# A change to a kernel

A Trainium2 kernel in raw Bass. Each change is traced through the code before it is run; then its result is given, and at the end why.

## The inputs

From the reference program:

~~~python
kernel_name = 'mk_gps_d1_gnn_r8_305a37'
~~~

The reference program's inputs, by name, type and shape:

~~~text
x: float32 [12500, 256]
src: int32 [200000]
dst: int32 [200000]
L0_gnn_weight: float32 [256, 256]
L0_gnn_attn_l: float32 [4, 64]
L0_gnn_attn_r: float32 [4, 64]
L0_mix_Wq: float32 [256, 256]
L0_mix_Wk: float32 [256, 256]
L0_mix_Wv: float32 [256, 256]
L0_mix_Wm: float32 [256, 256]
L0_mix_W1: float32 [512, 512]
L0_mix_W2: float32 [512, 256]
L0_mix_g1: float32 [256]
L0_mix_b1: float32 [256]
L0_mix_g2: float32 [256]
L0_mix_b2: float32 [256]
L0_ffn_sW1: float32 [256, 256]
L0_ffn_sb1: float32 [256]
L0_ffn_sW2: float32 [256, 128]
L0_ffn_sb2: float32 [128]
L0_ffn_sW3: float32 [128, 256]
L0_ffn_sb3: float32 [256]
L0_ffn_eW1: float32 [4, 256, 128]
L0_ffn_eb1: float32 [4, 128]
L0_ffn_eW2: float32 [4, 128, 64]
L0_ffn_eb2: float32 [4, 64]
L0_ffn_eW3: float32 [4, 64, 256]
L0_ffn_eb3: float32 [4, 256]
L0_ffn_gW: float32 [256, 4]
L0_ffn_gb: float32 [4]
~~~

## The kernel

This version passes the check below. Parts that the changes do not touch are left out, as marked.

~~~python
from contextlib import ExitStack
import concourse.bass as bass
from concourse import mybir
F32 = mybir.dt.float32
F32R = mybir.dt.float32r
I32 = mybir.dt.int32
ALU = mybir.AluOpType
ACT = mybir.ActivationFunctionType
AXX = mybir.AxisListType.X
N_NODES = 12500
C = 256
HEADS, HEAD_CH = 4, 64
MIX_HEADS, MIX_CH = 8, 32
EXPERTS, TOPK = 4, 2
LN_EPS, ATT_EPS = 1e-5, 1e-6
P = 128
R = 125
T = 4
GR = R * T
NG = N_NODES // GR
CK = C // P
BANK = 512
XT_W = C + HEADS
XA_W = XT_W + HEADS
KX_W = C + 2
W_AT, W_TOTAL = {}, 0
for _name, _chunks, _cols in (("Wq", 2, 256), ("W1", 4, 512), ("W2", 4, 256), ("sW1", 2, 256), ("sW2", 2, 128),
                              ("sW3", 1, 256), ("eW1", 8, 128), ("eW2", 4, 128), ("eW3", 2, 256)):
    W_AT[_name] = (W_TOTAL, _cols)
    W_TOTAL += _chunks * _cols
SEMAPHORES = (
    "base", "den", "den_rows", "dx", "e1_lo", "e1_mm", "e1_relu", "e2_hi", "e2_lo", "e2_mm", "e2_relu", "e2g",
    "g_hi", "g_split", "gate_rows", "gates", "gath", "gb", "gnn", "gw", "h_lo", "h_mm", "h_relu", "hb_mm", "ident", "lg", "lg_mm", "lt_mm",
    "idx0", "idx1", "k_exp", "k_hi", "k_mm", "k_split", "kf", "kvT", "kv_mm", "kx", "kxT", "kxs", "kxt_mm", "mT",
    "mT_hi", "m_mm", "m_norm", "masks", "mt", "mv_m", "mv_x", "mv_x1", "mv_y", "mv_z", "out", "out_mm", "p1_act",
    "p1_dve", "p1_pe", "p1_pool", "q", "q_den", "q_exp", "q_min", "q_mm", "qz", "qz_hi", "rs_m", "rs_x", "rs_x1", "rs_y",
    "rs_z", "s1_lo", "s1_mm", "s1_relu", "s2_lo", "s2_mm", "s2_relu", "scaleT", "scale_t", "soft_exp", "soft_sub",
    "st0", "st1", "t", "tab0", "tab1", "tables", "top_exp", "w2", "w2_mean", "w_first", "w_hi", "w_later", "w_lo",
    "w_split1", "x0", "x1", "x1T", "x1T_hi", "x1t", "xT", "xT_hi", "x_norm", "x_split", "xmid", "xn1", "xr_hi",
    "xr_ones", "xt2", "xt_mm", "xts", "y", "y0", "y1", "zT", "z_hi", "z_norm", "zeroed", "zt",
)
FIRST_LOADS, LATER_LOADS = 4, 29
def gps_layer(nc, A):
    ctx = ExitStack()
    with ctx:
        def sb(name, shape, dt=F32, stack=ctx):
            return stack.enter_context(nc.sbuf_tensor(name, shape, dt))
        S = {name: ctx.enter_context(nc.semaphore("s_" + name)) for name in SEMAPHORES}
        def due(count):
            return not isinstance(count, int) or count > 0
        table_xt = nc.dram_tensor("table_xt", [N_NODES, XT_W], F32)
        table_al = nc.dram_tensor("table_al", [N_NODES, HEADS], F32)
        xt_rows = table_xt.ap().rearrange("(g p j) n -> g p j n", p=R, j=T)
        al_rows = table_al.ap().rearrange("(g p j) n -> g p j n", p=R, j=T)
        x_rows = A["x"].rearrange("(g p j) n -> g p j n", p=R, j=T)
        out_rows = A["out"].rearrange("(g p j) n -> g p j n", p=R, j=T)
        src_rows = A["src"][0:N_NODES].rearrange("(g p j) -> g p j", p=R, j=T)
        dst_rows = A["dst"][0:N_NODES].rearrange("(g p j) -> g p j", p=R, j=T)
        ident = sb("ident", [P, P])
        w_hi = sb("w_hi", [P, W_TOTAL], F32R)
        w_lo = sb("w_lo", [P, W_TOTAL], F32R)
        out_bias = sb("out_bias", [P, C], F32R)
        gate_sel = sb("gate_sel", [P, 2, P], F32R)
        gate_w = sb("gate_w", [P, CK, 2, P], F32R)
        ksum_h = sb("ksum_h", [P, CK, MIX_HEADS])
        den_sel = sb("den_sel", [P, CK, P], F32R)
        g_hi = sb("g_hi", [P, CK, C], F32R)
        g_lo = sb("g_lo", [P, CK, C], F32R)
        g2_bc = sb("g2_bc", [R, C])
        b2_bc = sb("b2_bc", [R, C])
        h_bias = sb("h_bias", [P, 4])
        s1_bias = sb("s1_bias", [P, 2])
# ... lines 73 to 87 left out
        LX, LM, LY, LZ = (0, 4), 1, 2, 3
# ... lines 89 to 97 left out
        qf = sb("qf", [P, CK, GR])
        idx = [sb(f"idx{n}", [R, 2, T], I32) for n in range(2)]
        ctx1 = ExitStack()
        w_raw = sb("w_raw", [P, W_TOTAL], stack=ctx1)
# ... lines 102 to 135 left out
        h_hi = sb("h_hi", [P, 4, GR], F32R)
        h_lo = sb("h_lo", [P, 4, GR], F32R)
        z_hi = sb("z_hi", [P, CK, GR], F32R)
        z_lo = sb("z_lo", [P, CK, GR], F32R)
# ... lines 140 to 156 left out
        top_hi = sb("top_hi", [R, T, EXPERTS], F32R)
        gnn = sb("gnn", [R, T, HEAD_CH])
        psum = ctx.enter_context(nc.psum_tensor("psum", [P, 8, BANK], F32))
        def colT(b, n=None):
            return psum[:, b, 0:GR] if n is None else psum[:, b:b + n, 0:GR]
        def rowt(b, j):
            return psum[0:R, b + j // 2, (j % 2) * C:(j % 2 + 1) * C]
        def rows4(b):
            return psum[0:R, b:b + 2, :].rearrange("p b (j n) -> p (b j) n", j=2)
        def wslice(t, name, chunk, lo=0, n=None):
            at, cols = W_AT[name]
            at += chunk * cols + lo
            return t[:, at:at + (cols if n is None else n)]
        def split_mm(pe, out, w, x, first, last):
            (wh, wl), (xh, xl) = w, x
            pe.matmul(out, wh, xh, start=first, stop=False)
            pe.matmul(out, wh, xl, start=False, stop=False)
            return pe.matmul(out, wl, xh, start=False, stop=last)
        block = ctx.enter_context(nc.Block())
        def steps(eng, step, first, last):
            turns = (last - first) // 2
            with eng.Fori(first, first + 2 * turns, 2) as i:
                step(i, first % 2)
                step(i + 1, (first + 1) % 2)
            for i in range(first + 2 * turns, last):
                step(i, i % 2)
        def dma16(v, par):
            return 16 * (v // 2 + 1) if isinstance(v, int) else 8 * (v - par) + 16
        def load_idx(sp, v, par):
            sp.dma_start(idx[par][:, 0, :], src_rows[v]).then_inc(S[f"idx{par}"], 16)
            sp.dma_start(idx[par][:, 1, :], dst_rows[v]).then_inc(S[f"idx{par}"], 16)
        def wr(name, chunks):
            at, cols = W_AT[name]
            return w_raw[:, at:at + chunks * cols].rearrange("p (c n) -> p c n", c=chunks)
        def rows_of(name):
            return A[name].rearrange("(c p) n -> p c n", p=P)
        def column(name):
            return A[name].rearrange("(c p) -> p c", p=P)
# ... lines 195 to 199 left out
        def enter_phase2(eng):
            eng.wait_ge(S["p1_pe"], 1)
            eng.wait_ge(S["p1_act"], 1)
            eng.wait_ge(S["p1_dve"], 1)
            eng.wait_ge(S["p1_pool"], 1)
            eng.wait_ge(S["tables"], 1)
        @block.sync
        def _(sp):
            def load_x(v, par, prefix):
                sp.dma_start(xb[par][:], x_rows[v]).then_inc(S[f"{prefix}{par}"], 16)
# ... lines 210 to 220 left out
            def load(to, of):
                sp.dma_start(to, of, allow_slow_non_contiguous=True).then_inc(S["w_later"], 16)
# ... lines 223 to 228 left out
            load(wr("eW1", 8), A["L0_ffn_eW1"].rearrange("e (c p) n -> p (e c) n", p=P))
            load(wr("eW3", 2), A["L0_ffn_eW3"].rearrange("e g n -> (e g) n").rearrange("(q p) n -> p q n", p=P))
            load(gw_raw[:], rows_of("L0_ffn_gW"))
            load(wv[:], rows_of("L0_mix_Wv"))
            load(wm[:], rows_of("L0_mix_Wm"))
            load(g1_col[:], column("L0_mix_g1"))
            load(b1_col[:], column("L0_mix_b1"))
            load(s1_bias[:], column("L0_ffn_sb1"))
            load(s2_bias[:], column("L0_ffn_sb2"))
            load(e1_bias[:], A["L0_ffn_eb1"].rearrange("e p -> p e"))
            load(e2_bias[:], A["L0_ffn_eb2"].rearrange("e g -> (e g)").rearrange("(q p) -> p q", p=P))
            load(g2_bc[:], A["L0_mix_g2"].partition_broadcast(R))
            load(b2_bc[:], A["L0_mix_b2"].partition_broadcast(R))
            for e in range(EXPERTS):
                load(ew2_halves[:, e, e % 2, :], A["L0_ffn_eW2"][e])
            for at in (0, 32, 64):
                load(ob_raw[at:at + EXPERTS, :], A["L0_ffn_eb3"])
                load(ob_raw[at + EXPERTS:at + EXPERTS + 1, :], A["L0_ffn_sb3"].rearrange("(o n) -> o n", o=1))
            def phase1(v, par):
                if not isinstance(v, int) or v + 3 < NG:
                    sp.wait_ge(S["xn1"], T * (v + 2))
                    load_x(v + 3, 1 - par, "x")
                elif v + 2 <= NG:
                    sp.wait_ge(S["xn1"], T * (v + 2))
                    load_x((v + 3) % 2, (v + 3) % 2, "y")
                    load_idx(sp, (v + 3) % 2, (v + 3) % 2)
                sp.wait_ge(S["xts"], 2 * (v + 1))
                sp.dma_start(xt_rows[v], xts[par][:, :, 0:XT_W]).then_inc(S[f"tab{par}"], 16)
                sp.dma_start(al_rows[v], xts[par][:, :, XT_W:XA_W]).then_inc(S[f"tab{par}"], 16)
            steps(sp, phase1, 0, NG - 5)
            for v in range(NG - 5, NG):
                phase1(v, v % 2)
            sp.wait_ge(S["tab0"], 32 * ((NG + 1) // 2))
            sp.wait_ge(S["tab1"], 32 * (NG // 2))
            sp.nop().then_inc(S["tables"], 1)
            enter_phase2(sp)
            sp.dma_start(gb_bc[:], A["L0_ffn_gb"].partition_broadcast(R)).then_inc(S["gw"], 16)
            def phase2(i, par, a=True, c=True, more=True):
                if a and more:
                    sp.wait_ge(S["gath"], 128 * (i + 1))
                    load_idx(sp, i + 2, par)
                if c:
                    if due(i - 1):
                        sp.wait_ge(S["out"], i - 1)
                    sp.dma_start(out_rows[i - 2], xmid[par][:]).then_inc(S[f"st{par}"], 16)
                if a and more:
                    sp.wait_ge(S["t"], i + 1)
                    load_x(i + 2, par, "y")
            phase2(0, 0, c=False)
            phase2(1, 1, c=False)
            steps(sp, phase2, 2, NG - 2)
            for i in range(NG - 2, NG + 2):
                phase2(i, i % 2, a=i < NG, more=False)
            sp.wait_ge(S["st0"], 16 * ((NG + 1) // 2))
            sp.wait_ge(S["st1"], 16 * (NG // 2))
        @block.tensor
        def _(pe):
            def transposes(src, b, done, norm=None, before=0):
                for j in range(T):
                    if norm is not None:
                        pe.wait_ge(S[norm], before + j + 1)
                    for c in range(CK):
                        last = pe.transpose(psum[:, b + c, j * R:(j + 1) * R], src[:, j, c * P:(c + 1) * P],
                                            ident[0:R, 0:R])
                last.then_inc(S[done], 1)
            def tile(t, c, j):
                return t[:, c, j * R:(j + 1) * R]
            def p1_transpose(v, par):
                if due(v):
                    pe.wait_ge(S["x1T"], v)
                transposes(xn1[par], 0, "x1t", "xn1", T * v)
            def p1_k(v, par):
                pe.wait_ge(S["x1T"], v + 1)
                if due(v):
                    pe.wait_ge(S["kf"], v)
                for j in range(T):
                    for c in range(CK):
                        last = split_mm(pe, rowt(2, j), (tile(x1T_hi[par], c, j), tile(x1T_lo[par], c, j)),
                                        (wk_hi[:, c, :], wk_lo[:, c, :]), c == 0, c == CK - 1)
                last.then_inc(S["k_mm"], 1)
            def p1_table(v, par, pair):
                if due(2 * v + pair):
                    pe.wait_ge(S["xts"], 2 * v + pair)
                for j in (2 * pair, 2 * pair + 1):
                    for c in range(CK):
                        last = split_mm(pe, psum[0:R, 4 + j % 2, 0:XA_W],
                                        (tile(x1T_hi[par], c, j), tile(x1T_lo[par], c, j)),
                                        (wx_hi[:, c, :], wx_lo[:, c, :]), c == 0, c == CK - 1)
                last.then_inc(S["xt_mm"], 1)
            def p1_kx(v, par, pair, first=False, last=False):
                if pair == 0:
                    pe.wait_ge(S["k_split"], v + 1)
                    pe.wait_ge(S["x_split"], v + 1)
                for j in (2 * pair, 2 * pair + 1):
                    for q in range(CK):
                        end = split_mm(pe, psum[:, 6 + q, 0:KX_W],
                                       (k_hi[par][:, j, q * P:(q + 1) * P], k_lo[par][:, j, q * P:(q + 1) * P]),
                                       (xr_hi[par][:, j, :], xr_lo[par][:, j, :]),
                                       first and j == 0, last and j == T - 1)
                if pair == 1:
                    end.then_inc(S["kx"], 1)
            def phase1(v, par, kx=True, more=True):
                p1_k(v, par)
                if more:
                    p1_transpose(v + 1, 1 - par)
                for pair in range(2):
                    p1_table(v, par, pair)
                    if kx:
                        p1_kx(v - 1, 1 - par, pair, first=isinstance(v, int) and v == 1)
            def hidden(name, chunk, o, b, x, n=CK):
                for c in range(n):
                    last = split_mm(pe, colT(b), (wslice(w_hi, name, chunk + c, o * P, P),
                                                  wslice(w_lo, name, chunk + c, o * P, P)),
                                    (x[0][:, c, :], x[1][:, c, :]), c == 0, c == n - 1)
                return last
            def p2_transpose_x(i):
                transposes(row_n, 2, "xt2", "x_norm", T * i)
            def p2_q(i):
                pe.wait_ge(S["xT"], i + 1)
                for q in range(CK):
                    last = hidden("Wq", 0, q, 6 + q, (xT_hi, xT_lo))
                last.then_inc(S["q_mm"], 1)
            def p2_den(i):
                pe.wait_ge(S["q"], i + 1)
                for j in range(T):
                    for q in range(CK):
                        last = pe.matmul(psum[0:R, 6, j * MIX_HEADS:(j + 1) * MIX_HEADS], tile(qf, q, j),
                                         ksum_h[:, q, :], start=q == 0, stop=q == CK - 1)
                last.then_inc(S["den"], 1)
            pe.wait_ge(S["ident"], 1)
            p1_transpose(0, 0)
            pe.wait_ge(S["w_split1"], 1)
            phase1(0, 0, kx=False)
            phase1(1, 1)
            steps(pe, phase1, 2, NG - 1)
            phase1(NG - 1, (NG - 1) % 2, more=False)
            pe.wait_ge(S["w_later"], 16 * LATER_LOADS)
            for o in range(4):
                for c in range(CK):
                    last = pe.matmul(psum[:, 0, o:o + 1], wslice(w_raw, "W1", 2 + c, o * P, P), b1_col[:, c:c + 1],
                                     start=c == 0, stop=c == CK - 1)
            last.then_inc(S["hb_mm"], 1)
            for pair in range(2):
                p1_kx(NG - 1, (NG - 1) % 2, pair, last=True)
# ... lines 373 to 375 left out
            for c in range(CK):
                for q in range(CK):
                    last = pe.transpose(psum[:, 4 + c, q * P:(q + 1) * P], kx[:, q, c * P:(c + 1) * P], ident[:])
            last.then_inc(S["kxt_mm"], 1)
            pe.wait_ge(S["kxT"], 1)
# ... lines 381 to 391 left out
            def w1_part(half, o, b, x):
                for c in range(CK):
                    k = 2 * half + c
                    last = split_mm(pe, colT(b), (wslice(w_hi, "W1", k, o * P, P), wslice(w_lo, "W1", k, o * P, P)),
                                    (x[0][:, c, :], x[1][:, c, :]), k == 0, k == 3)
                return last
            def w2_pair(i, pair, c):
                if pair == 0:
                    if due(2 * i):
                        pe.wait_ge(S["h_lo"], 2 * i)
                if c:
                    if pair == 1:
# ... lines 404 to 406 left out
                for j in (2 * pair, 2 * pair + 1):
                    for k in range(4):
                        last = split_mm(pe, rowt(0, j), (tile(h_hi, k, j), tile(h_lo, k, j)),
                                        (wslice(w_hi, "W2", k), wslice(w_lo, "W2", k)), k == 0, k == 3)
                last.then_inc(S["w2"], 1)
            def phase2(i, par, a=True, b=True, c=True, started=False):
                xT, mT, zT = (xT_hi, xT_lo), (mT_hi, mT_lo), (z_hi, z_lo)
                def transpose_scales():
                    if c:
                        if due(i - 1):
                            pe.wait_ge(S["gate_rows"], i - 1)
                    if a:
                        pe.wait_ge(S["den_rows"], i + 1)
                    elif b:
                        if due(4 * (i - 1) + 4):
                            pe.wait_ge(S["h_relu"], 4 * (i - 1) + 4)
                    for j in range(T):
                        last = pe.transpose(psum[:, 7, j * R:(j + 1) * R], scale_rows[:, j, :], ident[0:R, 0:R])
                    last.then_inc(S["scale_t"], 1)
                def logits_of_z():
                    for c in range(CK):
                        pe.matmul(colT(1), gate_w[:, c, 0, :], z_hi[:, c, :], start=c == 0, stop=False)
                        last = pe.matmul(colT(1), gate_w[:, c, 1, :], z_lo[:, c, :], start=False, stop=c == CK - 1)
                    return last
                def hidden_of_xn():
                    w1_part(0, 0, 4, xT)
                    w1_part(0, 1, 5, xT)
                if b:
# ... lines 435 to 441 left out
                    for o in range(2):
                        w1_part(1, o, 4 + o, mT).then_inc(S["h_mm"], 1)
                if c:
                    if not b:
# ... lines 446 to 448 left out
                if b:
                    for o in range(2, 4):
                        w1_part(1, o, 4 + o, mT).then_inc(S["h_mm"], 1)
                if a and not started:
                    if due(i - 2):
                        pe.wait_ge(S["out"], i - 2)
                    p2_transpose_x(i)
                if c:
                    if due(i - 1):
                        pe.wait_ge(S["zT"], i - 1)
                    if b:
                        if due(4 * (i - 1) + 2):
                            pe.wait_ge(S["h_relu"], 4 * (i - 1) + 2)
                    else:
                        if due(2 * (i - 2)):
                            pe.wait_ge(S["e2g"], 2 * (i - 2))
                    hidden("sW1", 0, 0, 5, zT).then_inc(S["s1_mm"], 1)
                    logits_of_z().then_inc(S["lg_mm"], 1)
                    hidden("sW1", 0, 1, 0, zT).then_inc(S["s1_mm"], 1)
                if a and not started:
                    if b:
                        if due(4 * (i - 1) + 4):
                            pe.wait_ge(S["h_relu"], 4 * (i - 1) + 4)
                    p2_q(i)
                if c:
                    if not a:
                        if due(i - 2):
                            pe.wait_ge(S["out"], i - 2)
                    pe.wait_ge(S["lg"], i - 1)
                    for e in range(EXPERTS):
                        if e == 2:
                            pe.wait_ge(S["s1_relu"], 2 * (i - 2) + 1)
                            for j in range(T):
                                last = pe.transpose(psum[0:R, 5, j * P:(j + 1) * P], logitsT[:, j * R:(j + 1) * R],
                                                    ident[:])
                            last.then_inc(S["lt_mm"], 1)
                        hidden("eW1", 2 * e, 0, 1 + e, zT).then_inc(S["e1_mm"], 1)
                if b and not c:
# ... lines 487 to 505 left out
                if c:
# ... lines 507 to 519 left out
                    for q in range(2):
                        last = pe.matmul(colT(4 + q), gate_sel[:, q, :], scaleT[:], start=True, stop=True)
                    last.then_inc(S["gb"], 1)
                if a:
                    if not c:
                        if b:
                            if due(4 * (i - 1) + 2):
                                pe.wait_ge(S["h_relu"], 4 * (i - 1) + 2)
                        hidden_of_xn()
                    pe.wait_ge(S["qz"], i + 1)
# ... lines 530 to 556 left out
            p2_den(0)
            pe.wait_ge(S["g_split"], 1)
            phase2(0, 0, b=False, c=False, started=True)
            phase2(1, 1, c=False)
# ... lines 561 to 565 left out
        def _(act):
            def normalize(out, src, which, done):
                for j in range(T):
                    act.activation(out[:, j, :], src(j), ACT.Identity, bias=nm[which][:, j:j + 1],
                                   scale=rs[which][:, j:j + 1]).then_inc(S[done], 1)
            def p1_norm(v, par):
                act.wait_ge(S["rs_x1"], v + 1)
                if due(v - 1):
                    act.wait_ge(S["x1t"], v - 1)
                if due(v - 1):
                    act.wait_ge(S["x_split"], v - 1)
                normalize(xn1[par], lambda j: xb[par][:, j, :], LX[par], "xn1")
            def p1_copyT(v, par):
                act.wait_ge(S["x1t"], v + 1)
                if due(2 * (v - 1)):
                    act.wait_ge(S["xt_mm"], 2 * (v - 1))
                act.activation(x1T_hi[par][:], colT(0, 2), ACT.Copy).then_inc(S["x1T_hi"], 1)
            def phase1(v, par, more=2):
                act.wait_ge(S["k_mm"], v + 1)
                if due(v):
                    act.wait_ge(S["k_split"], v)
                act.activation(kf[:], rows4(2), ACT.Exp).then_inc(S["k_exp"], 1)
                if more >= 1:
                    p1_copyT(v + 1, 1 - par)
                for pair in range(2):
                    act.wait_ge(S["xt_mm"], 2 * v + pair + 1)
                    if pair == 0:
                        if due(2 * dma16(v - 2, par)):
                            act.wait_ge(S[f"tab{par}"], 2 * dma16(v - 2, par))
                    act.activation(xts[par][:, 2 * pair:2 * pair + 2, :], psum[0:R, 4:6, 0:XA_W],
                                   ACT.Copy).then_inc(S["xts"], 1)
                if more >= 2:
                    p1_norm(v + 2, par)
# ... lines 599 to 618 left out
            def p2_norm_x(i, par):
                act.wait_ge(S["rs_x"], i + 1)
                normalize(row_n, lambda j: xb[par][:, j, :], LX[par], "x_norm")
            def p2_copy_xT(i):
                act.wait_ge(S["xt2"], i + 1)
                act.activation(xT_hi[:], colT(2, 2), ACT.Copy).then_inc(S["xT_hi"], 1)
            def p2_exp(i):
                act.wait_ge(S["q_min"], i + 1)
                act.activation(qf[:], qf[:], ACT.Exp).then_inc(S["q_exp"], 1)
# ... lines 628 to 633 left out
            act.activation(g_hi[:], psum[:, 5, :].rearrange("p (q n) -> p q n", q=CK),
                           ACT.Copy).then_inc(S["g_hi"], 1)
            act.drain().then_inc(S["p1_act"], 1)
            def relu_split(out, hi, b, bias, count, mm, done):
                if due(count):
                    act.wait_ge(S[mm], count)
                act.activation(out, colT(b), ACT.Relu, bias=bias)
                act.activation(hi, colT(b), ACT.Relu, bias=bias).then_inc(S[done], 1)
            def copy_scales(i):
                act.wait_ge(S["scale_t"], i + 1)
                act.activation(scaleT[:], colT(7), ACT.Copy).then_inc(S["scaleT"], 1)
            def soft_exp(i, a, c):
                act.wait_ge(S["soft_sub"], i + 1)
                part = soft[:, 0 if c else 1:2 if a else 1, :, :]
                act.activation(part, part, ACT.Exp).then_inc(S["soft_exp"], 1)
            def phase2(i, par, a=True, b=True, c=True, started=False):
# ... lines 650 to 685 left out
                if c:
                    if due(i - 2):
                        act.wait_ge(S["s2_lo"], i - 2)
                    for o in range(2):
                        relu_split(relu[2][:, o, :], s1_hi[:, o, :], 5 if o == 0 else 0, s1_bias[:, o:o + 1],
                                   2 * (i - 2) + o + 1, "s1_mm", "s1_relu")
                        if o == 0:
                            act.wait_ge(S["lg_mm"], i - 1)
                            act.activation(logitsT[:], colT(1), ACT.Copy).then_inc(S["lg"], 1)
                if a and not started:
                    p2_exp(i)
                if c:
                    for e in range(EXPERTS):
                        if e == 0:
                            if b:
                                act.wait_ge(S["h_lo"], 2 * (i - 1) + 1)
                            else:
                                act.wait_ge(S["e2_lo"], i - 2)
                        if e == 2:
                            if b:
                                act.wait_ge(S["h_lo"], 2 * (i - 1) + 2)
                            else:
                                act.wait_ge(S["e1_lo"], 2 * (i - 2))
# ... lines 709 to 712 left out
                    if due(i - 1):
                        act.wait_ge(S["gates"], i - 1)
                    act.activation(top_e[:], soft[:, 0, :, :], ACT.Exp).then_inc(S["top_exp"], 1)
                if a:
# ... lines 717 to 739 left out
                if a:
                    act.wait_ge(S["rs_m"], i + 1)
                    act.wait_ge(S["xt2"], i + 1)
                    normalize(row_n, lambda j: rowt(6, j), LM, "m_norm")
                if a and not c:
                    soft_exp(i, a, c)
            enter_phase2(act)
# ... lines 747 to 753 left out
        def _(dve):
            tt, ts, stt = dve.tensor_tensor, dve.tensor_scalar, dve.scalar_tensor_tensor
            def stats(which, tiles, src):
                for j in tiles:
                    dve.bn_stats(bn[which % 4][:, j, :], src(j))
            def aggregate(which, done):
                dve.drain()
                for j in range(T):
                    last = dve.bn_aggr(mv[which][:, j, :], bn[which % 4][:, j, :])
                last.then_inc(S[done], 1)
            def p1_stats(v, par):
                dve.drain()
                if due(dma16(v, par)):
                    dve.wait_ge(S[f"x{par}"], dma16(v, par))
                if due(v - 1):
                    dve.wait_ge(S["rs_x1"], v - 1)
                stats(LX[par], range(T), lambda j: xb[par][:, j, :])
                aggregate(LX[par], "mv_x1")
# ... lines 772 to 786 left out
            def p1_lowT(v, par):
                dve.wait_ge(S["x1T_hi"], v + 1)
                tt(x1T_lo[par][:], colT(0, 2), x1T_hi[par][:], ALU.subtract).then_inc(S["x1T"], 1)
            def phase1(v, par, more=2):
                if more >= 2:
                    p1_stats(v + 2, par)
                if due(v - 1):
                    dve.wait_ge(S["kx"], v - 1)
                dve.wait_ge(S["xn1"], T * (v + 1))
                if isinstance(v, int) and v < 2:
                    dve.wait_ge(S["xr_ones"], 1)
                dve.tensor_copy(xr_hi[par][:, :, 0:C], xn1[par][:]).then_inc(S["xr_hi"], 1)
                dve.wait_ge(S["k_exp"], v + 1)
                ts(kf[:], kf[:], 1.0, None, ALU.min)
                if more >= 1:
                    p1_lowT(v + 1, 1 - par)
                dve.drain()
                stt(kf[:], rows4(2), 1.0, kf[:], ALU.add, ALU.max).then_inc(S["kf"], 1)
                dve.drain()
                dve.tensor_copy(k_hi[par][:], kf[:]).then_inc(S["k_hi"], 1)
# ... lines 807 to 812 left out
            def small_constants():
# ... lines 814 to 819 left out
                for e in range(EXPERTS):
                    tt(gate_sel[:, e // 2, e % 2 * HEAD_CH:(e % 2 + 1) * HEAD_CH],
                       ident[:, e:e + 1].broadcast_to([P, HEAD_CH]),
                       ident[:, 32 + e:33 + e].broadcast_to([P, HEAD_CH]), ALU.add)
                per = MIX_HEADS // CK
                for h in range(MIX_HEADS):
                    tt(den_sel[:, h // per, h % per * MIX_CH:(h % per + 1) * MIX_CH],
                       ident[:, 8 + h:9 + h].broadcast_to([P, MIX_CH]),
                       ident[:, 40 + h:41 + h].broadcast_to([P, MIX_CH]), ALU.add)
                dve.wait_ge(S["zeroed"], 1)
                dve.tensor_copy(gate_w[:, :, 0, 0:EXPERTS], gw_raw[:])
# ... lines 831 to 842 left out
            def second_parts(n):
                dve.wait_ge(S["w_hi"], n + 1)
                lo, hi = plain_parts[n]
                tt(w_lo[:, lo:hi], w_raw[:, lo:hi], w_hi[:, lo:hi], ALU.subtract).then_inc(S["w_lo"], 1)
                if n == 1:
                    for k in range(4):
                        stt(wslice(w_lo, "W2", k), wslice(w_raw, "W2", k), w2_nmean[:, k:k + 1],
                            wslice(w_hi, "W2", k), ALU.add, ALU.subtract)
            def x_stats(v, par):
                if due(dma16(v, par)):
                    dve.wait_ge(S[f"y{par}"], dma16(v, par))
                if due(v - 1):
                    dve.wait_ge(S["rs_x"], v - 1)
                stats(LX[par], range(T), lambda j: xb[par][:, j, :])
                aggregate(LX[par], "mv_x")
            def p2_lowT(i):
                dve.wait_ge(S["xT_hi"], i + 1)
                tt(xT_lo[:], colT(2, 2), xT_hi[:], ALU.subtract).then_inc(S["xT"], 1)
            def p2_feature(i):
                dve.wait_ge(S["q_mm"], i + 1)
                if due(2 * i):
                    dve.wait_ge(S["qz_hi"], 2 * i)
                ts(qf[:], colT(6, 2), 0.0, None, ALU.min).then_inc(S["q_min"], 1)
                dve.wait_ge(S["q_exp"], i + 1)
                stt(qf[:], colT(6, 2), 0.0, qf[:], ALU.max, ALU.add).then_inc(S["q"], 1)
            for v in range(NG - 3, NG):
                if v == NG - 1:
                    dve.wait_ge(S["rs_x1"], NG)
                    x_stats(0, 0)
                phase1(v, v % 2, more=NG - 1 - v)
                if v == NG - 3:
                    small_constants()
                else:
                    second_parts(v - (NG - 3) - 1)
            second_parts(2)
            dve.wait_ge(S["kx"], NG)
            dve.tensor_copy(kx[:], psum[:, 6:8, 0:KX_W]).then_inc(S["kxs"], 1)
            for c in range(CK):
                stt(wslice(w_lo, "W1", 2 + c), wslice(w_raw, "W1", 2 + c), g1_col[:, c:c + 1],
                    wslice(w_hi, "W1", 2 + c), ALU.mult, ALU.subtract)
            p2_lowT(0)
            dve.wait_ge(S["hb_mm"], 1)
            dve.tensor_copy(h_bias[:], psum[:, 0, 0:4])
            dve.drain()
            per = MIX_HEADS // CK
            for q in range(CK):
                ts(ksum_h[:, q, q * per:(q + 1) * per], head_mask[:, 0:P:MIX_CH], kx[:, q, C:C + 1], None, ALU.mult)
            dve.wait_ge(S["kv_mm"], 1)
            for q in range(CK):
                last = tt(kvT[:, q, :], psum[:, 1, q * P:(q + 1) * P], head_mask[:], ALU.mult)
            last.then_inc(S["kvT"], 1)
            p2_feature(0)
            dve.wait_ge(S["g_hi"], 1)
            tt(g_lo[:], psum[:, 5, :].rearrange("p (q n) -> p q n", q=CK), g_hi[:],
               ALU.subtract).then_inc(S["g_split"], 1)
            dve.drain().then_inc(S["p1_dve"], 1)
            def soft_chain_in(i, par, a, c):
                if a:
                    dve.wait_ge(S["gath"], 128 * (i + 1))
                    tt(soft[:, 1, :, :], ag[par][:], xg[par][:, :, C:C + HEADS], ALU.add)
                    dve.drain()
                if c:
                    dve.wait_ge(S["lt_mm"], i - 1)
                    rows = psum[0:R, 5, :].rearrange("p (j n) -> p j n", j=T)
                    tt(soft[:, 0, :, :], rows[:, :, EXPERTS:2 * EXPERTS],
                       gb_bc[:].unsqueeze(1).broadcast_to([R, T, EXPERTS]), ALU.add)
                    dve.drain()
                    tt(soft[:, 0, :, :], rows[:, :, 0:EXPERTS], soft[:, 0, :, :], ALU.add)
                if a:
                    stt(soft[:, 1, :, :], soft[:, 1, :, :], 0.01, soft[:, 1, :, :], ALU.mult, ALU.max)
                s, m = soft_views(a, c)
                dve.drain()
                dve.reduce_max(m, s, AXX)
                dve.drain()
                tt(s, s, m.unsqueeze(3).broadcast_to(s.shape), ALU.subtract).then_inc(S["soft_sub"], 1)
            def soft_views(a, c):
                lo, hi = (0 if c else 1), (2 if a else 1)
                return soft[:, lo:hi, :, :], soft_s[:, lo:hi, :]
            def soft_chain_out(i, a, c):
                s, m = soft_views(a, c)
                dve.wait_ge(S["soft_exp"], i + 1)
                dve.reduce_sum(m, s, AXX)
                dve.drain()
                dve.reciprocal(m, m)
                dve.drain()
                last = tt(s, s, m.unsqueeze(3).broadcast_to(s.shape), ALU.mult)
                if c:
                    last.then_inc(S["gates"], 1)
                dve.drain()
            def compare(i):
                g = soft[:, 0, :, :]
                for n, op in enumerate((ALU.is_ge, ALU.is_gt)):
                    tt(cmpb[:, :, :, n, :], g.unsqueeze(2).broadcast_to([R, T, EXPERTS, EXPERTS]),
                       g.unsqueeze(3).broadcast_to([R, T, EXPERTS, EXPERTS]), op)
                dve.drain()
                cm = cmpb[:].rearrange("p t e n j -> p t (e n j)")
                tt(cm, cm, beats[:].rearrange("p e n j -> p (e n j)").unsqueeze(1).broadcast_to(
                    [R, T, 2 * EXPERTS * EXPERTS]), ALU.mult)
                dve.drain()
                dve.reduce_sum(rank[:], cmpb[:].rearrange("p t e n j -> p t e (n j)"), AXX)
            def top_weights(i):
# ... lines 944 to 958 left out
                for at in (0, 64):
                    dve.tensor_copy(scale_rows[:, :, at:at + EXPERTS], top_hi[:])
                tt(scale_rows[:, :, 32:32 + EXPERTS], top_e[:], top_hi[:], ALU.subtract).then_inc(S["gate_rows"], 1)
            def one_over_den(i):
                dve.wait_ge(S["den"], i + 1)
                ts(rden[:], psum[0:R, 6, 0:T * MIX_HEADS].rearrange("p (j h) -> p j h", j=T), ATT_EPS, None, ALU.add)
                dve.drain()
                dve.reciprocal(rden[:], rden[:])
                dve.drain()
                dve.tensor_copy(rden_hi[:], rden[:])
                dve.drain()
                dve.tensor_copy(scale_rows[:, :, 8:8 + MIX_HEADS], rden_hi[:])
                tt(scale_rows[:, :, 40:40 + MIX_HEADS], rden[:], rden_hi[:], ALU.subtract).then_inc(S["den_rows"], 1)
            def y_stats_end(i):
                if due(2 * i):
                    dve.wait_ge(S["w2"], 2 * i)
                stats(LY, (2, 3), lambda j: rowt(0, j))
                aggregate(LY, "mv_y")
            def residual(v, par, tiles):
                for j in tiles:
                    last = stt(base[:, j, :], xb[par][:, j, :], rs1[par][:, j:j + 1], b2_bc[:], ALU.mult, ALU.add)
                if T - 1 in tiles:
                    last.then_inc(S["t"], 1)
            def graph_layer(v, par):
# ... lines 983 to 985 left out
                for h in range(HEADS):
                    for j in range(T):
                        part = xg[par][:, j, h * HEAD_CH:(h + 1) * HEAD_CH]
                        al = soft[:, 1, j, h:h + 1]
                        if h == 0:
                            last = ts(gnn[:, j, :], part, al, nm[LX[par]][:, j:j + 1], ALU.mult, ALU.add)
                        else:
                            last = stt(gnn[:, j, :], part, al, gnn[:, j, :], ALU.mult, ALU.add)
                    if h == HEADS - 1:
                        last.then_inc(S["gnn"], 1)
                    dve.drain()
            def phase2(i, par, a=True, b=True, c=True, more=True, started=False):
                if b:
                    residual(i - 1, 1 - par, (0,))
# ... lines 1000 to 1007 left out
                if b:
                    residual(i - 1, 1 - par, (1, 2, 3))
                if a and not started:
                    p2_lowT(i)
                if a and not started:
                    p2_feature(i)
                if c:
# ... lines 1015 to 1018 left out
                if a:
                    one_over_den(i)
                if a and more:
                    x_stats(i + 1, 1 - par)
                if b:
# ... lines 1024 to 1027 left out
                    stats(LY, (0, 1), lambda j: rowt(0, j))
                if b and not c:
                    y_stats_end(i)
                if a:
# ... lines 1032 to 1037 left out
                    last.then_inc(S["qz"], 1)
                if b and c:
                    y_stats_end(i)
                if c:
                    if due(2 * (i - 1)):
                        dve.wait_ge(S["e2_relu"], 2 * (i - 1))
                    if due(i - 1):
                        dve.wait_ge(S["gb"], i - 1)
                    for q in range(2):
                        tt(relu[0][:, q, :], relu[0][:, q, :], colT(4 + q), ALU.mult).then_inc(S["e2g"], 1)
# ... lines 1048 to 1054 left out
                if c:
                    for q in range(2):
                        if due(2 * (i - 2) + q + 1):
                            dve.wait_ge(S["e2_hi"], 2 * (i - 2) + q + 1)
                        last = tt(h_lo[:, q, :], relu[0][:, q, :], h_hi[:, q, :], ALU.subtract)
                    last.then_inc(S["e2_lo"], 1)
                if b:
                    if due(i):
                        dve.wait_ge(S["rs_y"], i)
                    if due(dma16(i - 3, 1 - par)):
                        dve.wait_ge(S[f"st{1 - par}"], dma16(i - 3, 1 - par))
                    for j in range(T):
                        last = stt(xmid[1 - par][:, j, :], rowt(0, j), rs[LY][:, j:j + 1], g2_bc[:],
# ... lines 1068 to 1077 left out
                    aggregate(LZ, "mv_z")
                if a and not c:
                    dve.drain()
                    soft_chain_in(i, par, a, c)
# ... lines 1082 to 1089 left out
            phase2(1, 1, c=False)
            dve.wait_ge(S["gw"], 16)
            phase2(2, 0)
            steps(dve, phase2, 3, NG - 1)
            phase2(NG - 1, (NG - 1) % 2, more=False)
            phase2(NG, NG % 2, a=False)
            phase2(NG + 1, (NG + 1) % 2, a=False, b=False)
        @block.gpsimd
        def _(pool):
            ptt, pts = pool.tensor_tensor, pool.tensor_scalar
            def rstd(which, mvs, count, done, plus_one=None):
                if due(count):
                    pool.wait_ge(S[mvs], count)
                ptt(veps[which][:], mv[which][:, :, 1], eps[:], ALU.add)
                pts(nmean[which][:], mv[which][:, :, 0], -1.0, None, ALU.mult)
                pool.drain()
                ptt(rs[which][:], veps[which][:], neg_half[:], ALU.pow)
                pool.drain()
                if plus_one is not None:
                    pts(plus_one[:], rs[which][:], 1.0, None, ALU.add)
                ptt(nm[which][:], nmean[which][:], rs[which][:], ALU.mult).then_inc(S[done], 1)
            pool.memset(ident[:], 0.0)
            pool.memset(neg_half[:], -0.5)
            pool.memset(eps[:], LN_EPS)
            pool.drain()
            pool.affine_select(out=ident[:], in_=ident[:], compare_op=ALU.not_equal, fill=1.0, base=0,
                               pattern=[[-1, P]], channel_multiplier=1).then_inc(S["ident"], 1)
            rstd(LX[0], "mv_x1", 1, "rs_x1")
            pool.memset(ew2_raw, 0.0)
            pool.memset(gate_w[:].bitcast(F32), 0.0)
            pool.memset(out_bias[:].bitcast(F32), 0.0).then_inc(S["zeroed"], 1)
            for n in range(2):
                pool.memset(xr_hi[n][:, :, C:C + 1].bitcast(F32), 1.0)
                pool.memset(xr_hi[n][:, :, C + 1:C + 2].bitcast(F32), 0.0)
                last = pool.memset(xr_lo[n][:, :, C:C + 2].bitcast(F32), 0.0)
            last.then_inc(S["xr_ones"], 1)
            def p1_rstd(v, par):
                if due(T * (v - 1)):
                    pool.wait_ge(S["xn1"], T * (v - 1))
                rstd(LX[par], "mv_x1", v + 1, "rs_x1")
            def phase1(v, par, more=True):
                if more:
                    p1_rstd(v + 2, par)
                pool.wait_ge(S["xr_hi"], v + 1)
                if due(v - 1):
                    pool.wait_ge(S["kx"], v - 1)
                ptt(xr_lo[par][:, :, 0:C], xn1[par][:], xr_hi[par][:, :, 0:C], ALU.subtract).then_inc(S["x_split"], 1)
                pool.wait_ge(S["k_hi"], v + 1)
                ptt(k_lo[par][:], kf[:], k_hi[par][:], ALU.subtract).then_inc(S["k_split"], 1)
            p1_rstd(1, 1)
            phase1(0, 0)
            pool.memset(beats[:], 1.0)
            pool.memset(scale_rows[:], 0.0)
            pool.drain()
            for at in (0, 64):
                pool.memset(scale_rows[:, :, at + EXPERTS:at + EXPERTS + 1], 1.0)
            for n, sign in ((0, 1), (1, -1)):
                last = pool.affine_select(out=beats[:, :, n, :], in_=beats[:, :, n, :], compare_op=ALU.is_gt, fill=0.0,
                                          base=0, pattern=[[sign, EXPERTS], [-sign, EXPERTS]], channel_multiplier=0)
            last.then_inc(S["masks"], 1)
            phase1(1, 1)
            steps(pool, phase1, 2, NG - 3)
            def rs_of_x(v, par):
                if due(2 * dma16(v, par)):
                    pool.wait_ge(S[f"idx{par}"], 2 * dma16(v, par))
                if due(v - 1):
                    pool.wait_ge(S["t"], v - 1)
                if due(v - 1):
                    pool.wait_ge(S["gnn"], v - 1)
                rstd(LX[par], "mv_x", v + 1, "rs_x", plus_one=rs1[par])
            for v in range(NG - 3, NG):
                if v == NG - 1:
                    pool.wait_ge(S["xn1"], T * NG)
                    rs_of_x(0, 0)
                phase1(v, v % 2, more=v + 2 < NG)
            pool.drain().then_inc(S["p1_pool"], 1)
            def gathers(par):
                for j in range(T):
                    pool.indirect_dma_start(xg[par][:, j, :], None, table_xt.ap(), bass.IndirectOffsetOnAxis(
                        idx[par][:, 1, j:j + 1], 0)).then_inc(S["gath"], 16)
                    pool.indirect_dma_start(ag[par][:, j, :], None, table_al.ap(), bass.IndirectOffsetOnAxis(
                        idx[par][:, 0, j:j + 1], 0)).then_inc(S["gath"], 16)
            def low(out, src, hi, done):
                ptt(out, src, hi, ALU.subtract).then_inc(S[done], 1)
            def phase2(i, par, a=True, b=True, c=True, more=True):
                if a:
                    gathers(par)
                if b:
                    for n in range(2):
                        if due(4 * (i - 1) + 2 * n + 2):
                            pool.wait_ge(S["h_relu"], 4 * (i - 1) + 2 * n + 2)
                        low(h_lo[:, 2 * n:2 * n + 2, :], relu[n][:], h_hi[:, 2 * n:2 * n + 2, :], "h_lo")
                if c:
                    if due(2 * (i - 1)):
                        pool.wait_ge(S["s1_relu"], 2 * (i - 1))
                    low(s1_lo[:], relu[2][:], s1_hi[:], "s1_lo")
                if b:
                    if due(i):
                        pool.wait_ge(S["t"], i)
                    if due(i):
                        pool.wait_ge(S["gnn"], i)
                    bv = base[:].rearrange("p j (h d) -> p j h d", h=HEADS)
                    ptt(bv, bv, gnn[:].unsqueeze(2).broadcast_to([R, T, HEADS, HEAD_CH]),
                        ALU.add).then_inc(S["base"], 1)
                if c:
                    for n in range(2):
                        if due(4 * (i - 2) + 2 * n + 2):
                            pool.wait_ge(S["e1_relu"], 4 * (i - 2) + 2 * n + 2)
                        low(e1_lo[:, 2 * n:2 * n + 2, :], relu[n][:], e1_hi[:, 2 * n:2 * n + 2, :], "e1_lo")
                if a and more:
                    rs_of_x(i + 1, 1 - par)
                if b:
                    if due(i - 1):
                        pool.wait_ge(S["y"], i - 1)
                    rstd(LY, "mv_y", i, "rs_y")
                if c:
                    if due(i - 1):
                        pool.wait_ge(S["s2_relu"], i - 1)
                    low(s2_lo[:], relu[2][:, 0, :], s2_hi[:], "s2_lo")
                if a:
                    if due(T * i):
                        pool.wait_ge(S["m_norm"], T * i)
                    rstd(LM, "mv_m", i + 1, "rs_m")
                if b:
                    if due(T * (i - 1)):
                        pool.wait_ge(S["z_norm"], T * (i - 1))
                    rstd(LZ, "mv_z", i, "rs_z")
            enter_phase2(pool)
            phase2(0, 0, b=False, c=False)
            phase2(1, 1, c=False)
            phase2(2, 0)
            steps(pool, phase2, 3, NG - 1)
            phase2(NG - 1, (NG - 1) % 2, more=False)
            phase2(NG, NG % 2, a=False)
            phase2(NG + 1, (NG + 1) % 2, a=False, b=False)
_INS = ["x", "src", "dst", "L0_gnn_weight", "L0_gnn_attn_l", "L0_gnn_attn_r", "L0_mix_Wq", "L0_mix_Wk", "L0_mix_Wv",
        "L0_mix_Wm", "L0_mix_W1", "L0_mix_W2", "L0_mix_g1", "L0_mix_b1", "L0_mix_g2", "L0_mix_b2", "L0_ffn_sW1",
        "L0_ffn_sb1", "L0_ffn_sW2", "L0_ffn_sb2", "L0_ffn_sW3", "L0_ffn_sb3", "L0_ffn_eW1", "L0_ffn_eb1",
        "L0_ffn_eW2", "L0_ffn_eb2", "L0_ffn_eW3", "L0_ffn_eb3", "L0_ffn_gW", "L0_ffn_gb"]
def kernel(**inputs):
    import numpy as np
    import concourse.bacc as bacc
    from concourse.bass_utils import run_bass_kernel_spmd
    nc = bacc.Bacc("TRN2", target_bir_lowering=False, num_devices=1)
    arrays, aps = {}, {}
    for name in _INS:
        a = np.ascontiguousarray(inputs[name])
        arrays[f"in_{name}"] = a
        aps[name] = nc.dram_tensor(f"in_{name}", a.shape, mybir.dt.from_np(a.dtype), kind="ExternalInput").ap()
    aps["out"] = nc.dram_tensor("out_0", (N_NODES, C), F32, kind="ExternalOutput").ap()
    gps_layer(nc, aps)
    r = run_bass_kernel_spmd(nc, [arrays], core_ids=[0])
    return r.results[0]["out_0"]
~~~

## The check

Each version is built for the chip and then run in the instruction-level simulator with its race detector on. The run must end, and the outputs must be finite and agree with the reference within bounds. A version can fail by a data race, a semaphore race, a deadlock, NaN or inf, wrong values, a read of memory that it has not written, or a refusal by the build. The simulator fills memory that was never written with NaN and refuses most reads of bytes that still belong to an earlier tile.

## Change 1, to the kernel above

~~~diff
--- before.py
+++ after.py
@@ -1150,8 +1150,6 @@
             phase1(1, 1)
             steps(pool, phase1, 2, NG - 3)
             def rs_of_x(v, par):
-                if due(2 * dma16(v, par)):
-                    pool.wait_ge(S[f"idx{par}"], 2 * dma16(v, par))
                 if due(v - 1):
                     pool.wait_ge(S["t"], v - 1)
                 if due(v - 1):
@@ -1163,8 +1161,8 @@
                     rs_of_x(0, 0)
                 phase1(v, v % 2, more=v + 2 < NG)
             pool.drain().then_inc(S["p1_pool"], 1)
-            def gathers(par):
-                for j in range(T):
+            def gathers(v, par, tiles):
+                for j in tiles:
                     pool.indirect_dma_start(xg[par][:, j, :], None, table_xt.ap(), bass.IndirectOffsetOnAxis(
                         idx[par][:, 1, j:j + 1], 0)).then_inc(S["gath"], 16)
                     pool.indirect_dma_start(ag[par][:, j, :], None, table_al.ap(), bass.IndirectOffsetOnAxis(
@@ -1172,8 +1170,6 @@
             def low(out, src, hi, done):
                 ptt(out, src, hi, ALU.subtract).then_inc(S[done], 1)
             def phase2(i, par, a=True, b=True, c=True, more=True):
-                if a:
-                    gathers(par)
                 if b:
                     for n in range(2):
                         if due(4 * (i - 1) + 2 * n + 2):
@@ -1188,15 +1184,24 @@
                         pool.wait_ge(S["t"], i)
                     if due(i):
                         pool.wait_ge(S["gnn"], i)
+                    if a and more:
+                        pool.wait_ge(S[f"idx{1 - par}"], 2 * dma16(i + 1, 1 - par))
                     bv = base[:].rearrange("p j (h d) -> p j h d", h=HEADS)
                     ptt(bv, bv, gnn[:].unsqueeze(2).broadcast_to([R, T, HEADS, HEAD_CH]),
                         ALU.add).then_inc(S["base"], 1)
+                if a and more:
+                    if not b:
+                        pool.wait_ge(S[f"idx{1 - par}"], 2 * dma16(i + 1, 1 - par))
+                    gathers(i + 1, 1 - par, (0, 1))
                 if c:
                     for n in range(2):
                         if due(4 * (i - 2) + 2 * n + 2):
                             pool.wait_ge(S["e1_relu"], 4 * (i - 2) + 2 * n + 2)
                         low(e1_lo[:, 2 * n:2 * n + 2, :], relu[n][:], e1_hi[:, 2 * n:2 * n + 2, :], "e1_lo")
+                        if n == 0 and a and more:
+                            gathers(i + 1, 1 - par, (2,))
                 if a and more:
+                    gathers(i + 1, 1 - par, (3,) if c else (2, 3))
                     rs_of_x(i + 1, 1 - par)
                 if b:
                     if due(i - 1):
@@ -1215,6 +1220,8 @@
                         pool.wait_ge(S["z_norm"], T * (i - 1))
                     rstd(LZ, "mv_z", i, "rs_z")
             enter_phase2(pool)
+            pool.wait_ge(S["idx0"], 2 * dma16(0, 0))
+            gathers(0, 0, range(T))
             phase2(0, 0, b=False, c=False)
             phase2(1, 1, c=False)
             phase2(2, 0)
~~~

### Trace

1. The diff, hunk by hunk.
- Hunk 1: `rs_of_x` loses `pool.wait_ge(S[f"idx{par}"], 2 * dma16(v, par))`.
- Hunk 2: `gathers` takes `(v, par, tiles)`; same DMAs into `xg[par]`, `ag[par]`, reading `idx[par]`, semaphore `gath` +16 each.
- Hunk 3: `gathers(par)` at the top of pool `phase2` is removed.
- Hunk 4: pool `phase2(i)` now waits on `idx{1-par}` and issues the gathers of group i+1 into parity 1-par in three pieces: (0,1), (2,), (3,), or (0,1), (2,3) when c is false.
- Hunk 5: after `enter_phase2(pool)`, a wait on `idx0` and all gathers of group 0.

2. Are all gathers still issued? NG = 25. Group 0 comes from the prologue. Groups 1 to 24 come from `phase2(0)` to `phase2(23)`, where a and more hold. `phase2(24)` has `more=False` and issues none. With c false (i = 0, 1) the tiles are 0,1 then 2,3; with c true 0,1, then 2 at n == 0, then 3. Each group gives 8 DMAs × 16 = 128, total 25 × 128 = 3200, equal to the last vector wait `128 * (i + 1)` at i = 24.

3. Index waits. Prologue: `2 * dma16(0, 0)` = 32, met by `load_idx` at phase-1 v = 23, where (v+3) % 2 = 0. `phase2(0)` has b false and waits `idx1` ≥ 2·dma16(1,1) = 32, loaded at v = 22. `phase2(1)` waits `idx0` ≥ 2·16·2 = 64, loaded by sync `phase2(0)` after `gath` ≥ 128. In the loop, dma16(i+1, 1-par) = 8(i+par)+16; i = 3 gives 48, doubled 96, the third load of `idx0`. i = 23 gives `idx0` ≥ 416, the 13th load, from sync `phase2(22)`. The removed wait guarded only the gathers, since `rstd` reads no index. Every gather now has its own wait ahead of it.

4. Tables. The prologue gathers follow `enter_phase2`, which waits on `tables`, so `table_xt` and `table_al` are written first.

5. Write after read on `xg[1-par]`, `ag[1-par]`. Group i+1 overwrites the buffers of group i-1. Their readers are `soft_chain_in(i-1)` and `graph_layer(i-1)`; `gnn` is incremented on the last `stt` of the latter. Pool waits `pool.wait_ge(S["gnn"], i)` under b before the first gather, which covers group i-1. At i = 0, `xg[1]` has no earlier phase-2 reader, and `enter_phase2` covers phase 1. This hazard is closed by the `gnn` wait.

6. Does pulling the index wait forward deadlock? `idx` for group i+1 is loaded in sync `phase2(i-1)` after `gath` ≥ 128·i. Before that, sync `phase2(i-2)` waits on `out` ≥ i-3 and `t` ≥ i-1. Both come from earlier iterations and do not need `base` of iteration i. The group-i gathers were issued in pool `phase2(i-1)`. No cycle appears in the printed lines.

7. The shared semaphore `gath`. Two engines wait on it: sync with `sp.wait_ge(S["gath"], 128 * (i + 1))`, and vector with `dve.wait_ge(S["gath"], 128 * (i + 1))` in `soft_chain_in`. The question: can increments of group i+1 be unordered with a wait for 128(i+1)? The Trainium skill, "DMA: Bandwidth & Descriptors", warns that with two DMAs in flight on one semaphore, the later one's increments can fill the count before the earlier one has landed.

8. The passing code. The gathers of group i+1 stood at the top of pool `phase2(i+1)`. They came after `rstd(LM, "mv_m", i + 1, ...)` and, from i = 1, after many waits on vector progress in iteration i. For group 1 they followed `rs_of_x(1,1)`, with its `idx1` wait and `mv_x` ≥ 2. That `idx1` load dates from phase 1, so it did not order group 1 behind group 0. The printed order in vector `phase2(0)` is `aggregate`-type work first and `soft_chain_in` last under `a and not c`. So even the passing code seems to issue group 1 after `mv_m` ≥ 1, which may precede the vector wait at 128. Part of that vector code is left out, so the passing ordering at i = 0 cannot be fully confirmed. In wall time, group 0 is issued at the start of `phase2(0)` and group 1 a whole iteration later.

9. The changed code, first trips. Pool runs: `enter_phase2`; `idx0` ≥ 32; 8 DMAs of group 0; `phase2(0, 0, b=False, c=False)`. There every b and c block is skipped. The next lines are `idx1` ≥ 32, already met since phase 1, then `gathers(1, 1, (0, 1))` and `gathers(1, 1, (2, 3))`. So 16 DMAs are issued back to back with no wait that blocks, taking `gath` from 0 to 256. Pool never waits on `gath`, nor on anything that follows a `gath` wait, between the two groups.

10. Consequence for the waits at 128. Sync `phase2(0)` reaches `sp.wait_ge(S["gath"], 128)` right after `enter_phase2` and the `gb_bc` load. It can therefore be waiting while both groups are in flight. By the same skill page, DMA completions are not FIFO across engines, so 128 can be made up of group-1 increments while a group-0 gather is unfinished. Sync then runs `load_idx(sp, 2, 0)`, overwriting `idx[0]`, which group-0 gathers read. Vector `soft_chain_in(0)` likewise reads `ag[0]` and `xg[0]` after a count that does not prove they landed. The value 128 is reachable by different sets of increments.

11. Middle trips. Group i+1 for i ≥ 1 waits on `idx{1-par}`, loaded after sync saw `gath` ≥ 128·i only, which covers groups up to i-1. The `gnn` ≥ i wait also covers group i-1 only. At i = 5, these two waits show pool only `gath` ≥ 640 before group 6 is issued, while waits for 768 (group 5) stand on sync and vector. Group 5 was issued an iteration earlier, so in time it has probably landed, but these two waits do not order it.

12. Remaining places. No new buffer, operand type or engine is used; the unused `v` argument is harmless. The `(3,) if c else (2, 3)` choice is static. Parts of vector `phase2` and `graph_layer` are left out.

13. Weighing. Counts, index waits and the write-after-read order hold, and no deadlock appears. The first fault is at trip 0: groups 0 and 1 share `gath` and are in flight together on every schedule, while sync already waits for 128. That ambiguous wait comes before the `idx[0]` overwrite and the `xg[0]` read, which would be data races following from it. The doubt is step 8: the passing code's ordering is not fully visible, and the detector may tolerate part of this. The forecast is a semaphore race on `gath`, with a data race second.

Verdict before the run: it fails with a semaphore race (chance of passing: 14 in 100).

### Result

The version failed with a semaphore race.

~~~text
SemaphoreRace: SP (I-184) waits for semaphore $116 s_gath >= 128, which can be met by Pool (I-4702) (incremented it to 16), Pool (I-4705) (incremented it to 32), Pool (I-4708) (incremented it to 48), Pool (I-4711) (incremented it to 64), Pool (I-4714) (incremented it to 80), Pool (I-4717) (incremented it to 96), Pool (I-4720) (incremented it to 112), Pool (I-4723) (incremented it to 128) and also by Pool (I-4727) (incremented it to 144), Pool (I-4730) (incremented it to 160), Pool (I-4733) (incremented it to 176), Pool (I-4736) (incremented it to 192), Pool (I-4739) (incremented it to 208), Pool (I-4742) (incremented it to 224), Pool (I-4745) (incremented it to 240), Pool (I-4748) (incremented it to 256): on hardware the wait may pass after either.
~~~

## Trying a fix

Steps 9 and 10 found it. SP's wait for `s_gath` >= 128 can be met by group 0's increments, 16 to 128, or by group 1's, 144 to 256. A `gath` wait on Pool before each next group orders every trip.

~~~diff
--- before.py
+++ after.py
@@ -1193,4 +1193,5 @@
                     if not b:
                         pool.wait_ge(S[f"idx{1 - par}"], 2 * dma16(i + 1, 1 - par))
+                    pool.wait_ge(S["gath"], 128 * (i + 1))
                     gathers(i + 1, 1 - par, (0, 1))
                 if c:
~~~

Groups 0 to i add exactly 128 * (i + 1), and all were issued before this wait, so it can be met. Every increment of group i + 1 then follows those that sync and vector count. The index and `gnn` waits still guard the buffers, and no cycle appears. The remaining risk is a hidden reader of `xg` or `ag` in left-out vector lines, which the earlier gathers could expose. Chance of passing: 88 in 100.

The patched version passed the check.

The run confirms that the count at 128 is now unambiguous in the simulator; the patched version was not run on a chip. The patch cures the fault at trip 0. It gives up the overlap of groups 0 and 1 in flight and holds Pool's later work behind the wait at trip 0; the early issue in pieces stays.

## Why change 1 failed

The deciding rule comes from the Trainium skill, "DMA: Bandwidth & Descriptors": when DMAs in flight share one semaphore, early completions of the later ones can fill the count before the earlier ones have landed. Before the change, group i+1 was issued only after Pool's wait for `mv_m` ≥ i+1 and the drains in `rstd`, which stood between it and group i.

By the skill page a chip could be harmed too, through gathered rows read before they have landed (not run).

The trace in hindsight. Steps 9 and 10 decided it and held. Step 8 rested on left-out vector lines, and the results do not show what orders group 1 in the original kernel. It calls `soft_chain_in` the last work of vector `phase2(0)`, but lines 1082 to 1089, which follow that call, are left out, and the line that raises `mv_m` is not printed either. That kernel passed the same detector with the same shared `gath`. Steps 5 and 11 assumed that `gnn` ≥ i marks group i-1, with the call of `graph_layer` unprinted. No gap in the middle trips was shown by a run: the failure came at i = 0. The pass of the patched version supports steps 2, 3, 5 and 6 in the simulator. It shows none of step 10's data races, but it also has an added wait.

To carry over. When DMAs that share a completion semaphore are moved earlier, check for each wait on it that every increment the wait does not count is ordered after the wait or after the increments that it counts, starting with the prologue and first trip. If two groups can be in flight while a wait counts only the first, the count no longer says which landed.
